# A change to a kernel

A Trainium2 kernel in raw Bass. Each change is traced through the code before it is run; then its result is given, and at the end why.

## The inputs

The reference program's inputs, by name, type and shape:

~~~text
L0_attn_x: float32 [8, 512, 128]
L0_attn_Wq: float32 [128, 128]
L0_attn_bq: float32 [128]
L0_attn_Wk: float32 [128, 128]
L0_attn_bk: float32 [128]
L0_attn_Wv: float32 [128, 128]
L0_attn_bv: float32 [128]
L0_attn_Wo: float32 [128, 128]
L0_attn_bo: float32 [128]
L0_ffn_W1: float32 [8, 128, 512]
L0_ffn_b1: float32 [8, 512]
L0_ffn_W2: float32 [8, 512, 128]
L0_ffn_b2: float32 [8, 128]
L0_ffn_Wr: float32 [128, 8]
L0_ffn_br: float32 [8]
L1_attn_Wq: float32 [128, 128]
L1_attn_Wk: float32 [128, 128]
L1_attn_Wv: float32 [128, 128]
L1_attn_Wo: float32 [128, 128]
L1_ffn_router_w: float32 [16, 128]
L1_ffn_router_b: float32 [16]
L1_ffn_w1: float32 [16, 128, 512]
L1_ffn_b1: float32 [16, 512]
L1_ffn_w2: float32 [16, 512, 128]
L1_ffn_b2: float32 [16, 128]
~~~

## The kernel

This version passes the check below. Parts that the changes do not touch are left out, as marked.

~~~python
from contextlib import ExitStack
import concourse.bass as bass
import numpy as np
from concourse import mybir
ALU = mybir.AluOpType
ACT = mybir.ActivationFunctionType
F32 = mybir.dt.float32
BF16 = mybir.dt.bfloat16
I32 = mybir.dt.int32
U32 = mybir.dt.uint32
AX_X = mybir.AxisListType.X
P = 128
D = 128
BATCHES, SEQ = 8, 512
TOKENS = BATCHES * SEQ
NT = TOKENS // P
GT = SEQ // P
NG = NT // GT
# ... lines 19 to 29 left out
PAIRS = 2 * TOKENS
# ... lines 31 to 55 left out
def constant_layout():
    at, out = 0, {}
    for name, n in [("ident", P), ("before", P), ("ones", P), ("tokid", NT), ("eoff", E1),
# ... lines 59 to 65 left out
def constants():
# ... lines 67 to 75 left out
    put("tokid", np.arange(NT)[None, :] * P + p[:, None])
# ... lines 77 to 101 left out
def build(nc, x_in, cst_in, w_in, ex0_in, ex1_in, out):
# ... lines 103 to 106 left out
    with ctx:
        def sb(name, shape, dt=F32):
            return ctx.enter_context(nc.sbuf_tensor(name, shape, dt))
        def sem(name):
            return ctx.enter_context(nc.semaphore(name))
        X = sb("X", [P, NT, D])
        CST = sb("CST", [P, CN])
        WT = sb("WT", [P, WN])
        BST = sb("BST", [P, NT, 6])
        LN = sb("LN", [P, 12, NT])
        MEAN, RSTD = LN[:, 0, :], LN[:, 1, :]
        YC = sb("YC", [P, 2, 2, GT, D])
        GATE = sb("GATE", [P, 2, NT])
# ... lines 120 to 154 left out
        PL = cv([2, GT, E1])
        MB = cv([2, GT, E1], BF16)
        SUM = cv([2, E1], BF16)
        SUMF = cv([E1])
        R1 = cv([20, NT])
        SLOT = cv([2, NT], U32)
        RE = cv([8, E0])
        ETF = cv([MOE[0]["tiles"]])
        ET = cv([MOE[0]["tiles"]], I32)
        TT = cv([MOE[0]["tiles"], E0])
        TW = cv([MOE[0]["tiles"], E0])
        TSF = cv([2, MOE[0]["tiles"]])
        TS = cv([MOE[0]["tiles"]], I32)
        CNT = cv([E0], I32)
        JT = cv([E0, 16])
        XRB = cv([2, 2, GT, ROW])
        RKB = cv([2, GT * E0])
        shared = cv.at
        XR = cv([2, NT, ROW])
        WE = cv([RING, WROW])
        XP = cv([RING, S1, ROW])
        XPT = cv([PAIR, S1 * P])
        HT = cv([PAIR, FC, S1 * P])
        YS = cv([RING, S1, D])
        IDF = cv([RING, 3, S1])
        ID = cv([RING, S1], U32)
        behind = cv.at
        cv = Carver()
        cv.at = shared
        YF = cv([2, NT, D])
        cv = Carver()
        cv.at = shared
        QS = cv([QK_RING, 4, SEQ], BF16)
        KS = cv([QK_RING, 4, SEQ], BF16)
        QH = cv([HI_RING, 2, SEQ], BF16)
        KH = cv([HI_RING, 2, SEQ], BF16)
        PT = cv([2, 4, GT, SEQ])
        VA = cv([V_RING * GT, HEADS, HD + 1])
        MX = cv([2, 4, GT])
        NMB = cv([4 * GT], BF16)
        NMF = cv([2, 4 * GT])
        NMT = cv([P], BF16)
        OT = cv([SEQ])
        RD = cv([GT, 4])
        AO = cv([GT, D])
        AT = cv([SEQ])
        QF = cv([2, SEQ])
        QT = cv([2, SEQ])
        QR = cv([2, SEQ])
        QP = cv([PARTS, 2, SEQ], BF16)
        cv = Carver()
        cv.at = behind
        LQM = cv([2, SEQ])
        LQE = cv([2, SEQ])
        LQF = cv([2, SEQ])
        LKM = cv([2, GT, D])
        LKE = cv([2, GT, D])
        LKF = cv([2, GT, D])
        LV = cv([2, GT, D + 1])
        BD = cv([2, D + HEADS])
        LRD = cv([2, GT, HEADS])
        LDN = cv([2, GT, HEADS])
        LAO = cv([2, GT, D])
        LAT = cv([2, SEQ])
        ZERO = sb("ZERO", [P, S0, ROW])
        ones_bf = sb("ones_bf", [P, P], BF16)
        before_bf = sb("before_bf", [P, P], BF16)
        BUFS = [nc.dram_tensor("dispatched0", (E0 * REGION + SPARE, ROW), F32).ap(),
                nc.dram_tensor("dispatched1", (E1 * REGION, ROW), F32).ap()]
        YK = nc.dram_tensor("expert_out", (PAIRS + SLOTS, D), F32).ap()
        QKD = nc.dram_tensor("qk_products", (BATCHES, 2, PRODUCTS, P, SEQ), BF16).ap()
        s_x = [sem(f"x_loaded{c}") for c in range(XCHUNKS)]
        s_cst, s_wt = sem("cst_loaded"), sem("weights_loaded")
        s_zero, s_cleared = sem("zeros_made"), sem("scratch_cleared")
        s_dve, s_pool_chain = sem("dve_step"), sem("pool_step")
        s_var, s_sd = sem("variance_ready"), sem("deviation_ready")
        s_xs, s_tr, s_xt = sem("xs_ready"), sem("xs_transposed"), sem("xt_ready")
        s_row = sem("rows_copied")
        s_batch = [sem(f"batch_dispatched{u}") for u in range(2)]
        s_stats, s_rk = sem("batch_stats_ready"), sem("ranks_copied")
        s_lg, s_lgc = sem("logits_done"), sem("logits_copied")
        s_gap, s_ex = sem("score_gap_ready"), sem("gap_exp_ready")
        s_sum = sem("choices_summed")
        s_mask, s_rank = sem("chosen_ready"), sem("ranks_done")
        s_counts, s_tiles, s_tails = sem("counts_done"), sem("tiles_ready"), sem("tails_cleared")
        s_slot, s_disp = sem("slots_ready"), sem("rows_dispatched")
        s_xp = [sem(f"tile_rows_in{r}") for r in range(RING)]
        s_we = [sem(f"expert_in{r}") for r in range(RING)]
        s_xpt, s_xpc = sem("tile_transposed"), sem("tile_copied")
        s_h, s_g = sem("hidden_done"), sem("gelu_done")
        s_y, s_yc = sem("y_done"), sem("y_copied")
        s_yo = [sem(f"y_scattered{r}") for r in range(RING)]
        s_yin = [sem(f"y_gathered{u}") for u in range(2)]
        s_comb = sem("group_combined")
        s_out = sem("out_stored")
        s_yl, s_ys = [sem(f"last_y_loaded{b}") for b in range(NG)], sem("last_y_scaled")
        s_proj, s_rope, s_rot = sem("projected"), sem("rope_read"), sem("qk_roped")
        s_hi, s_r1, s_mid, s_lo = sem("hi_part"), sem("rest1"), sem("mid_part"), sem("lo_part")
        s_qd = sem("qk_parts_stored")
        s_fv, s_fd, s_fn = sem("route_variance_ready"), sem("route_deviation_ready"), sem("route_scale_ready")
        s_fm, s_fx, s_ft = sem("route_rows_centred"), sem("route_rows_ready"), sem("route_rows_turned")
        s_fc, s_wr, s_rope_in = sem("route_rows_copied"), sem("router_loaded"), sem("rope_loaded")
        s_st1, s_rs1 = sem("front_stats_ready"), sem("front_rstd_ready")
        s_xs2, s_tr2, s_xt2 = sem("batch_rows_ready"), sem("batch_rows_transposed"), sem("batch_rows_copied")
        s_av0 = sem("av_bank_cleared")
        s_v7, s_d7 = sem("last_variance_ready"), sem("last_deviation_ready")
        s_v0, s_d0 = sem("first_variance_ready"), sem("first_deviation_ready")
        s_rot0, s_hi0, s_r10 = sem("first_half_roped"), sem("first_hi_half"), sem("first_rest1_half")
        s_mid0, s_lo0 = sem("first_mid_half"), sem("first_lo_half")
        s_va, s_fill = sem("v_copied"), sem("stack_filled")
        s_st = [sem(f"stack_in{r}") for r in range(QK_RING)]
        s_hi_in = [sem(f"upper_stack_in{r}") for r in range(HI_RING)]
        s_nmi = [sem(f"max_rows_in{r}") for r in range(QK_RING)]
        s_e, s_exp = sem("scores_done"), sem("exp_done")
        s_m, s_mr = sem("max_scores_done"), sem("max_done")
        s_nmf, s_nmp, s_nmt = sem("negmax_ready"), sem("negmax_transposed"), sem("negmax_copied")
        s_av, s_ot = sem("av_done"), sem("av_copied")
        s_tp, s_td = sem("av_transposed"), sem("av_normalised")
        s_ap, s_at, s_op, s_od = sem("ao_transposed"), sem("at_copied"), sem("wo_done"), sem("residual_done")
        s_lq, s_lqe, s_lqf = sem("lin_q_done"), sem("lin_q_exp"), sem("lin_q_ready")
        s_lk, s_lke, s_lkf = sem("lin_kv_done"), sem("lin_k_exp"), sem("lin_k_ready")
        s_lv, s_kv, s_bd = sem("lin_v_ready"), sem("kv_done"), sem("kv_masked")
        s_ln, s_lao, s_la, s_lat = sem("lin_num_done"), sem("lin_out_ready"), sem("lin_out_t"), sem("lin_at_copied")
        s_lo2, s_lres = sem("lin_wo_done"), sem("lin_residual_done")
        s_l1v, s_l1d, s_l1x = sem("lin_variance_ready"), sem("lin_deviation_ready"), sem("lin_rows_ready")
        s_l1t, s_l1c = sem("lin_rows_turned"), sem("lin_rows_copied")
        s_l2v, s_l2d, s_l2x = sem("next_variance_ready"), sem("next_deviation_ready"), sem("next_rows_ready")
        s_l2t, s_l2c = sem("next_rows_turned"), sem("next_rows_copied")
        s_l1m, s_l2m = sem("lin_rows_centred"), sem("next_rows_centred")
        s_lmin, s_pl = sem("negative_part_ready"), sem("ranks_read")
        block = ctx.enter_context(nc.Block())
        def ffn_of(L):
            return sum(k in (FFN0, FFN1) for k in SUBLAYERS[:L])
        FFNS = [k for k in SUBLAYERS if k in (FFN0, FFN1)]
        def moe_of(f):
            return MOE[0 if FFNS[f] == FFN0 else 1]
        def first_kind(f):
            return sum(k == FFN0 for k in FFNS[:f])
        TILES0 = [sum(moe_of(j)["tiles"] for j in range(f)) for f in range(len(FFNS) + 1)]
        def rounds(f, r):
            return len(range(r, moe_of(f)["tiles"], RING))
        def rounds0(f, r):
            return sum(rounds(j, r) for j in range(f))
        def scattered0(f, r):
            return sum(rounds(j, r) * moe_of(j)["S"] * 16 for j in range(f))
        def chunks_held(S):
            return 4 if S * P <= 512 else 2
        def hidden_chunk(S, q):
            n = chunks_held(S)
            at = 2048 // n * (q % n)
            return PS[:, at:at + S * P]
        def fused(L):
            return L == 0 or SUBLAYERS[L - 1] in (FFN0, FFN1) and SUBLAYERS[L] in FUSED
        def under_attention(L):
            return L > 0 and SUBLAYERS[L - 1] == ATTN
        def hidden_route(L):
            return L > 0 and SUBLAYERS[L - 1] in (ATTN, LINATTN)
        def rows0(L):
            return NG * sum(k in (ATTN, LINATTN) for k in SUBLAYERS[:L])
        def routed_before(L):
            return NG * sum(k in (FFN0, FFN1) and not hidden_route(j) for j, k in enumerate(SUBLAYERS[:L]))
        def batch(n):
            return 0 <= n < NG
        class Chain:
            def __init__(self, eng, s):
                self.eng, self.s, self.n = eng, s, 0
            def __call__(self, ins):
                ins.then_inc(self.s, 1)
                self.n += 1
                self.eng.wait_ge(self.s, self.n)
            def many(self, *all_ins):
# ... lines 326 to 330 left out
        def _(sp):
            xs, n = x_in.rearrange("(t p) d -> p t d", p=P), NT // XCHUNKS
# ... lines 333 to 347 left out
            def fetch(L, i, u):
                f = ffn_of(L)
                src = YK[0:PAIRS, :].rearrange("(k t p) c -> p k t c", k=2, p=P)
                if not (isinstance(i, int) and i == 0):
                    sp.wait_ge(s_comb, i * 2 + (f * NG + u - 1))
                for k in range(2):
                    sp.dma_start(YC[:, u, k], src[:, k, bass.ds(i * (2 * GT) + u * GT, GT), :])\
# ... lines 355 to 359 left out
            def moe(L):
# ... lines 361 to 392 left out
                else:
                    sp.wait_ge(s_disp, 16 * 2 * NT * sum(k in (FFN0, FFN1) and not under_attention(j)
# ... lines 395 to 408 left out
                        load(i, RING + c)
                for c in range(RING * (whole + 1), tiles):
                    load(0, c)
                for r in range(RING):
                    sp.wait_ge(s_yo[r], scattered0(f + 1, r))
                if L + 1 < len(SUBLAYERS):
                    fetch(L, 0, 0)
                    fetch(L, 0, 1)
            def linear(L):
                fetches(L - 1)
            def attention(L):
                def store_queries(b, n):
                    sp.dma_start(QKD[b, 0, PARTS * n:PARTS * n + PARTS].rearrange("a r t -> r a t"),
                                 QP[:, :, 0, :]).then_inc(s_qd, 16)
                def store_keys(b, n):
                    sp.dma_start(QKD[b, 1, PARTS * n:PARTS * n + PARTS].rearrange("a r t -> r a t"),
                                 QP[:, n, 1, :].unsqueeze(1).to_broadcast((P, PARTS, SEQ))).then_inc(s_qd, 16)
                def store(b):
                    sp.wait_ge(s_lo, b)
                    for n in range(PARTS):
                        store_queries(b, n)
                        store_keys(b, n)
                def store_first():
                    sp.wait_ge(s_lo0, 1)
                    for n in range(PARTS):
                        store_queries(0, n)
                    sp.wait_ge(s_lo0, 2)
                    for n in range(PARTS):
                        store_keys(0, n)
                def load(G):
                    b, g, r, z = G // 4, G % 4, G % QK_RING, G % HI_RING
                    q, k = [QKD[b, w].rearrange("a (d h) t -> (a d) (h t)", h=HEADS) for w in range(2)]
                    own = slice(4 * g * SEQ, 4 * (g + 1) * SEQ)
                    upper = slice((4 * g + 2) * SEQ, 4 * (g + 1) * SEQ)
                    if G >= HI_RING:
                        sp.wait_ge(s_m, 8 * (G - HI_RING) + 8)
                    if G >= QK_RING:
                        sp.wait_ge(s_e, 16 * (G - QK_RING) + 16)
                    sp.dma_start(QS[0:QK_ROWS, r].rearrange("r h t -> r (h t)"), q[:, own]).then_inc(s_st[r], 16)
                    sp.dma_start(KS[0:QK_ROWS, r].rearrange("r h t -> r (h t)"), k[:, own]).then_inc(s_st[r], 16)
                    sp.dma_start(QH[HALF:P, z].rearrange("r h t -> r (h t)"), q[0:HALF, upper]).then_inc(s_hi_in[z], 16)
                    sp.dma_start(KH[HALF:P, z].rearrange("r h t -> r (h t)"), k[0:HALF, upper]).then_inc(s_hi_in[z], 16)
                def max_rows(G):
                    r = G % QK_RING
                    sp.wait_ge(s_nmt, G + 1)
                    for k in range(2):
                        sp.dma_start(QS[M_ROW + k:M_ROW + k + 1, r].rearrange("o h (a t) -> o (h a) t", t=P),
                                     NMT[16 * k:16 * k + 16, :]).then_inc(s_nmi[r], 16)
                sp.wait_ge(s_fill, 2)
                for G in range(-EARLY, GROUPS):
                    b, g = G // 4, G % 4
                    if 0 <= G + 3 < GROUPS:
                        if g == 1:
                            sp.wait_ge(s_qd, STORES * (b + 2))
                        load(G + 3)
                    if 0 <= G + 1 < GROUPS:
                        max_rows(G + 1)
                    if g == 0 and 2 <= b + 2 < NG:
                        fetch(L - 1, (b + 2) // 2, b % 2)
                    if G == -4:
                        store_first()
                    elif g == 0 and batch(b + 1):
                        store(b + 1)
            for L, kind in enumerate(SUBLAYERS):
                if kind in (FFN0, FFN1):
                    moe(L)
                elif kind == ATTN:
                    attention(L)
                else:
                    linear(L)
            L = len(SUBLAYERS) - 1
            res = out.rearrange("(t p) d -> p t d", p=P)
            src = YK[0:PAIRS, :].rearrange("(k t p) c -> p k t c", k=2, p=P)
            for b in range(NG):
                cols = slice(b * GT, b * GT + GT)
                sp.dma_start(YF[:, 0, cols], src[:, 0, cols, :]).then_inc(s_yl[b], 16)
            for b in range(NG):
                cols = slice(b * GT, b * GT + GT)
                sp.wait_ge(s_comb, NG * ffn_of(L) + b + 1)
                sp.dma_start(res[:, cols, :], X[:, cols, :]).then_inc(s_out, 16)
            sp.wait_ge(s_out, 16 * NG)
        @block.gpsimd
        def _(pool):
            nc.gpsimd.memset(ZERO[:, :, :], 0.0).then_inc(s_zero, 1)
            chain = Chain(pool, s_pool_chain)
            def moe(L):
                f = ffn_of(L)
                m, T0 = moe_of(f), TILES0[ffn_of(L)]
                S, tiles = m["S"], m["tiles"]
                buf = BUFS[0 if S == S0 else 1]
                if S == S1:
                    pool.wait_ge(s_cleared, CLEARED)
                for t in range(0 if hidden_route(L) else NT):
                    if t % GT == 0:
# ... lines 503 to 508 stand in the diff
                    pool.wait_ge(s_zero, 1)
                    pool.wait_ge(s_disp, 16 * 2 * NT)
                    pool.memset(QS[64:STACK], 0.0).then_inc(s_fill, 1)
                    pool.memset(KS[64:STACK], 1.0).then_inc(s_fill, 1)
                def scatter(i, c):
                    tau, r = i * RING + c, c % RING
                    pool.wait_ge(s_yc, T0 + tau + 1)
                    pool.nop(nofuse=True)
                    for s in range(S):
                        pool.indirect_dma_start(YK, bass.IndirectOffsetOnAxis(ap=ID[:, r, s:s + 1], axis=0),
                                                YS[:, r, s, :], None).then_inc(s_yo[r], 16)
                whole = tiles // RING
                for i in range(0, whole):
                    for c in range(RING):
                        scatter(i, c)
                for c in range(RING * whole, tiles):
                    scatter(0, c)
            def linear(L):
                f = ffn_of(L + 1)
                pool.wait_ge(s_l1v, 1)
                chain(pool.memset(LN[:, 7, :], -0.5))
                def deviation_of(b, s_in, s_out):
                    a = [LN[:, k, b * GT:b * GT + GT] for k in range(12)]
                    pool.wait_ge(s_in, b + 1)
                    chain(pool.tensor_tensor(a[9], a[6], a[7], ALU.pow))
                    chain(pool.tensor_tensor(a[10], a[9], a[9], ALU.mult))
                    chain(pool.tensor_tensor(a[11], a[10], a[6], ALU.mult))
                    chain(pool.tensor_scalar(a[10], a[11], -0.5, 1.5, ALU.mult, ALU.add))
                    pool.tensor_tensor(a[1], a[9], a[10], ALU.mult).then_inc(s_out, 1)
                def dispatch(r, half):
                    pool.wait_ge(s_row, NG * f + r + 1)
                    pool.wait_ge(s_slot, NG * f + r + 1)
                    for j in range(2 * half, 2 * half + 2):
                        t = r * GT + j
                        for k in range(2):
                            pool.indirect_dma_start(BUFS[1], bass.IndirectOffsetOnAxis(ap=SLOT[:, k, t:t + 1], axis=0),
                                                    XR[:, k, t, :], None).then_inc(s_disp, 16)
                for i in range(-2, NG + 2):
                    if batch(i - 2):
                        dispatch(i - 2, 0)
                    if batch(i + 2):
                        deviation_of(i + 2, s_l1v, s_l1d)
                    if batch(i - 2):
                        dispatch(i - 2, 1)
                    if batch(i):
                        deviation_of(i, s_l2v, s_l2d)
            def attention(L):
                def deviations(b):
                    cols = slice(b * GT, b * GT + GT)
                    pool.wait_ge(s_st1, b + 1)
                    deviation(cols).then_inc(s_rs1, 1)
                def rotate(b):
                    pool.wait_ge(s_rope, 4 * b + 4)
                    pool.tensor_tensor(QF[:, :, :], QF[:, :, :], QT[:, :, :], ALU.add).then_inc(s_rot, 1)
                    pool.wait_ge(s_hi, b)
                    pool.tensor_tensor(QR[:, :, :], QF[:, :, :], QP[:, 0], ALU.subtract).then_inc(s_r1, 1)
                    pool.wait_ge(s_mid, b)
                    pool.tensor_tensor(QP[:, 2], QR[:, :, :], QP[:, 1], ALU.subtract).then_inc(s_lo, 1)
                pool.wait_ge(s_fill, 2)
                pool.wait_ge(s_st1, 1)
                chain(pool.memset(LN[:, 7, :], -0.5))
                chain(pool.memset(SUM[:, 0], 0.0))
                for b in range(-EARLY // 4, NG):
                    if batch(b - 2):
                        route_rows(L + 1, b - 2)
                    if batch(b + 1) and b + 1 > 0:
                        rotate(b + 1)
                    if batch(b - 3):
                        route_slots(L + 1, b - 3)
                        send_rows(L + 1, b - 3, 0, 3)
                    if batch(b + 2) and b + 2 > 0:
                        deviations(b + 2)
# ... lines 581 to 590 left out
            def deviation(cols):
                me, m2e, mo, m2o = [BST[:, cols, k] for k in (1, 2, 4, 5)]
                a = [LN[:, k, cols] for k in range(12)]
# ... lines 594 to 606 left out
            def route_tags(L, r):
                f, u, cols = ffn_of(L), r % 2, slice(r * GT, r * GT + GT)
                if r >= 2:
                    pool.wait_ge(s_batch[u], 16 * 2 * GT * (r // 2))
                for k in range(2):
                    chain(pool.tensor_scalar(XRB[:, u, k, :, D], cst("tokid")[:, cols],
                                             TAG * (f + 1) + k * TOKENS, None, ALU.add))
            def route_rows(L, r):
                f, u, t0 = ffn_of(L), r % 2, r * GT
                cols = slice(t0, t0 + GT)
                rows = XRB[:, u]
                pool.wait_ge(s_stats, r + 1)
                chain(deviation(cols))
# ... lines 620 to 629 left out
            def route_slots(L, r):
                f, u, E = ffn_of(L), r % 2, E0
                cols = slice(r * GT, r * GT + GT)
# ... lines 633 to 650 left out
                chain(pool.tensor_tensor(R1[:, 9:11, cols].unsqueeze(3), PL[:, :, :, 12:13], PL[:, :, :, 13:14],
                                         ALU.add))
                pool.tensor_copy(SLOT[:, :, cols], R1[:, 9:11, cols]).then_inc(s_slot, 1)
# ... lines 654 to 669 left out
        def _(act):
            def route(L):
                f, z = ffn_of(L), routed_before(L)
                def root(b):
                    cols = slice(b * GT, b * GT + GT)
                    act.wait_ge(s_fv, z + b + 1)
                    act.activation(LN[:, 7, cols], LN[:, 6, cols], ACT.Sqrt).then_inc(s_fd, 1)
# ... lines 677 to 738 left out
            def attention(L):
# ... lines 740 to 764 left out
                def last_deviation():
                    cols = slice((NG - 1) * GT, NG * GT)
                    act.wait_ge(s_v7, 1)
                    act.activation(LN[:, 8, cols], LN[:, 6, cols], ACT.Sqrt).then_inc(s_d7, 1)
# ... lines 769 to 832 left out
                    act.wait_ge(s, b + 1)
                    for j in range(GT):
                        t = b * GT + j
                        ins = act.activation(rows[:, j, 0:D], X[:, t, :], ACT.Identity, bias=LN[:, 8, t:t + 1])
                    ins.then_inc(s_mid, 1)
                def scale(rows, b, s_mid, s_in, s_out):
                    act.wait_ge(s_mid, b + 1)
                    act.wait_ge(s_in, b + 1)
                    for j in range(GT):
                        t = b * GT + j
                        ins = act.activation(rows[:, j, 0:D], rows[:, j, 0:D], ACT.Identity, scale=RSTD[:, t:t + 1])
                    ins.then_inc(s_out, 1)
                def front_centre(b):
                    if b >= 2:
                        act.wait_ge(s_l1t, b - 1)
                    centre(XS[:, b % 2], b, s_l1v, s_l1m)
                def front_scale(b):
                    scale(XS[:, b % 2], b, s_l1m, s_l1d, s_l1x)
                def front_rows(b):
                    act.wait_ge(s_l1t, b + 1)
                    if b > 0:
                        act.wait_ge(s_lk, b)
                    act.activation(XT[:, 0, :], bank(0), ACT.Copy).then_inc(s_l1c, 1)
                def features(b):
                    u = b % 2
                    kv = PS[:, 1024:2048].rearrange("p (a b) -> p a b", a=GT)
                    act.wait_ge(s_lq, b + 1)
                    if b >= 2:
                        act.wait_ge(s_lqf, b - 1)
                    act.activation(LQM[:, u], bank(1), ACT.Relu, scale=-1.0).then_inc(s_lmin, 1)
                    act.wait_ge(s_lk, b + 1)
                    if b >= 2:
                        act.wait_ge(s_kv, b - 1)
                    act.activation(LV[:, u, :, 0:D], kv[:, :, D:2 * D], ACT.Copy).then_inc(s_lv, 1)
                    act.activation(LKM[:, u], kv[:, :, 0:D], ACT.Relu, scale=-1.0).then_inc(s_lmin, 1)
                    act.wait_ge(s_lmin, 2 * b + 2)
                    act.activation(LQE[:, u], LQM[:, u], ACT.Exp, scale=-1.0).then_inc(s_lqe, 1)
                    act.activation(LKE[:, u], LKM[:, u], ACT.Exp, scale=-1.0).then_inc(s_lke, 1)
                def out_rows(b):
                    act.wait_ge(s_la, b + 1)
                    act.activation(LAT[:, b % 2], bank(7), ACT.Copy).then_inc(s_lat, 1)
                def batch_centre(r):
                    centre(XR[:, 0, r * GT:r * GT + GT], r, s_l2v, s_l2m)
                def batch_scale(r):
                    scale(XR[:, 0, r * GT:r * GT + GT], r, s_l2m, s_l2d, s_l2x)
                def batch_rows(r):
                    act.wait_ge(s_l2t, r + 1)
                    if r > 0:
                        act.wait_ge(s_lg, NG * f + r)
                    act.activation(XT[:, 1, :], bank(0), ACT.Copy).then_inc(s_l2c, 1)
                def second_rows(r):
                    act.wait_ge(s_l2x, r + 1)
                    act.activation(XR[:, 1, r * GT:r * GT + GT, 0:D], XR[:, 0, r * GT:r * GT + GT, 0:D], ACT.Copy)\
                       .then_inc(s_row, 1)
                for i in range(-2, NG + 1):
                    if batch(i + 1):
                        front_rows(i + 1)
                    if batch(i - 1):
                        batch_centre(i - 1)
                        batch_scale(i - 1)
                        batch_rows(i - 1)
                        second_rows(i - 1)
                    if batch(i):
                        out_rows(i)
                    if batch(i + 1):
                        features(i + 1)
                    if batch(i + 2):
                        front_centre(i + 2)
                        front_scale(i + 2)
            def second_experts(L):
                f = ffn_of(L)
                src = YK[0:PAIRS, :].rearrange("(k t p) c -> p k t c", k=2, p=P)
                for r in range(RING):
                    act.wait_ge(s_yo[r], scattered0(f + 1, r))
                for b in range(NG):
                    cols = slice(b * GT, b * GT + GT)
                    act.dma_start(YF[:, 1, cols], src[:, 1, cols, :]).then_inc(s_yl[b], 16)
                for b in range(NG):
                    act.wait_ge(s_yl[b], 32)
                    for t in range(b * GT, b * GT + GT):
                        ins = act.activation(YF[:, 1, t, :], YF[:, 1, t, :], ACT.Identity, scale=GATE[:, 1, t:t + 1])
                    ins.then_inc(s_ys, 1)
            for L, kind in enumerate(SUBLAYERS):
                if kind in (FFN0, FFN1):
                    moe(L)
                elif kind == ATTN:
                    attention(L)
                else:
                    linear(L)
            second_experts(len(SUBLAYERS) - 1)
        @block.tensor
        def _(pe):
            pe.wait_ge(s_cst, 16)
            def route(L):
                f, z = ffn_of(L), routed_before(L)
                E = moe_of(f)["E"]
                wr = wt("r0" if SUBLAYERS[L] == FFN0 else "r1")
                def turn_rows(b):
                    pe.wait_ge(s_fx, z + b + 1)
                    if b >= 2:
                        pe.wait_ge(s_fc, z + b - 1)
                    for j in range(GT):
                        mm = pe.transpose(bank(b % 2, P * j, P * j + P), XR[:, 0, b * GT + j, 0:D], ident)
                    mm.then_inc(s_ft, 1)
                def logits(b):
                    u = b % 2
                    pe.wait_ge(s_fc, z + b + 1)
                    if b >= 2:
                        pe.wait_ge(s_lgc, NG * f + b - 1)
                    for j in range(GT):
                        mm = pe.matmul(bank(2 + u, E * j, E * j + E), XT[:, u, P * j:P * j + P], wr,
                                       start=True, stop=True)
                    mm.then_inc(s_lg, 1)
                def ranks(b):
                    u = b % 2
                    pe.wait_ge(s_mask, NG * f + b + 1)
                    m_ = MB[:, u].rearrange("p a b -> p (a b)")[:, 0:GT * E]
                    pe.matmul(bank(4 + u, 0, GT * E), before_bf[:, :], m_, start=True, stop=False)
                    for j in range(GT - 1):
                        pe.matmul(bank(4 + u, E * (j + 1), E * GT).rearrange("p (a b) -> p a b", b=E), ones_bf[:, :],
                                  m_[:, E * j:E * j + E].unsqueeze(1).to_broadcast((P, GT - 1 - j, E)),
                                  start=False, stop=False)
                    pe.matmul(bank(4 + u, 0, GT * E).rearrange("p (a b) -> p a b", b=E), ones_bf[:, :],
                              SUM[:, u, 0:E].unsqueeze(1).to_broadcast((P, GT, E)), start=False, stop=True)\
                      .then_inc(s_rank, 1)
                turn_rows(0)
                if L == 0:
                    pe.wait_ge(s_wr, 16)
                logits(0)
                ranks(0)
                turn_rows(1)
                logits(1)
                for b in range(1, NG):
                    if b + 1 < NG:
                        turn_rows(b + 1)
                        logits(b + 1)
                    ranks(b)
                if L == 0:
                    pe.wait_ge(s_wt, 16)
            def moe(L):
                f = ffn_of(L)
                m, T0 = moe_of(f), TILES0[ffn_of(L)]
                E, S, tiles = m["E"], m["S"], m["tiles"]
                N = S * P
                if not hidden_route(L):
                    route(L)
                if S == S0:
                    pe.wait_ge(s_sum, first_kind(f) + 1)
                    pe.matmul(bank(6, 0, E), ones_bf[:, :], SUM[:, 0, 0:E], start=True, stop=True).then_inc(s_counts, 1)
                    pe.wait_ge(s_tiles, first_kind(f) + 1)
                pe.wait_ge(s_slot, NG * (f + 1))
                def turn(i, c):
                    tau, r = i * RING + c, c % RING
                    pe.wait_ge(s_xp[r], i * 16 + 16 * (rounds0(f, r) + c // RING + 1))
                    if not (isinstance(i, int) and i == 0 and c == 0):
# ... lines 988 to 1243 left out
                        pe.wait_ge(s_lres, b)
                    for j in range(GT):
                        mm = pe.transpose(bank(7, P * j, P * j + P), LAO[:, b % 2, j, :], ident)
                    mm.then_inc(s_la, 1)
                def project(b):
                    pe.wait_ge(s_lat, b + 1)
                    for j in range(GT):
                        mm = pe.matmul(bank(7, P * j, P * j + P), LAT[:, b % 2, P * j:P * j + P], wt("lo"),
                                       start=True, stop=True)
                    mm.then_inc(s_lo2, 1)
                def turn_rows(r):
                    pe.wait_ge(s_l2x, r + 1)
                    pe.wait_ge(s_l1c, min(r + 3, NG))
                    for j in range(GT):
                        mm = pe.transpose(bank(0, P * j, P * j + P), XR[:, 0, r * GT + j, 0:D], ident)
                    mm.then_inc(s_l2t, 1)
                def logits(r):
                    pe.wait_ge(s_l2c, r + 1)
                    if r + 1 < NG:
                        pe.wait_ge(s_bd, r + 2)
                    else:
                        pe.wait_ge(s_pl, r)
                    for j in range(GT):
                        mm = pe.matmul(bank(4, E1 * j, E1 * j + E1), XT[:, 1, P * j:P * j + P], wt("r1"),
                                       start=True, stop=True)
                    mm.then_inc(s_lg, 1)
                def ranks(r):
                    pe.wait_ge(s_mask, NG * f + r + 1)
                    m_ = MB[:, r % 2].rearrange("p a b -> p (a b)")
                    pe.matmul(bank(4, 0, GT * E1), before_bf[:, :], m_, start=True, stop=False)
                    for j in range(GT - 1):
                        pe.matmul(bank(4, E1 * (j + 1), E1 * GT).rearrange("p (a b) -> p a b", b=E1), ones_bf[:, :],
                                  m_[:, E1 * j:E1 * j + E1].unsqueeze(1).to_broadcast((P, GT - 1 - j, E1)),
                                  start=False, stop=False)
                    pe.matmul(bank(4, 0, GT * E1).rearrange("p (a b) -> p a b", b=E1), ones_bf[:, :],
                              SUM[:, r % 2].unsqueeze(1).to_broadcast((P, GT, E1)), start=False, stop=True)\
                      .then_inc(s_rank, 1)
                for i in range(-1, NG + 1):
                    if batch(i + 1):
                        turn_front(i + 1)
                    if batch(i):
                        sums(i)
                    if batch(i - 1):
                        turn_rows(i - 1)
                    if batch(i):
                        numerators(i)
                    if batch(i - 1):
                        logits(i - 1)
                    if batch(i + 1):
                        queries(i + 1)
                    if batch(i):
                        turn_out(i)
                    if batch(i + 1):
                        keys_values(i + 1)
                    if batch(i):
                        project(i)
                    if batch(i - 1):
                        ranks(i - 1)
            for L, kind in enumerate(SUBLAYERS):
                if kind in (FFN0, FFN1):
                    moe(L)
                elif kind == ATTN:
                    attention(L)
                else:
                    linear(L)
        @block.vector
        def _(dve):
            chain = Chain(dve, s_dve)
            def group_stats(t0):
                for j in range(GT):
                    ins = dve.bn_stats(BST[:, bass.ds(t0 + j, 1), :].rearrange("p a b -> p (a b)"),
                                       X[:, bass.ds(t0 + j, 1), :].rearrange("p a b -> p (a b)"))
                return ins
            def combine_last(L):
                f = ffn_of(L)
                for b in range(NG):
                    dve.wait_ge(s_yl[b], 32)
                    for t in range(b * GT, b * GT + GT):
                        ins = dve.scalar_tensor_tensor(out=X[:, t, :], in0=YF[:, 0, t, :], scalar=GATE[:, 0, t:t + 1],
                                                       in1=X[:, t, :], op0=ALU.mult, op1=ALU.add)
                    chain(ins)
                    dve.wait_ge(s_ys, b + 1)
                    xb = X[:, b * GT:b * GT + GT, :]
                    dve.tensor_tensor(xb, xb, YF[:, 1, b * GT:b * GT + GT, :], ALU.add).then_inc(s_comb, 1)
            def normalise(L, i, u, *waits):
                for s, n in waits:
                    dve.wait_ge(s, n)
                for j in range(GT):
                    t = i * (2 * GT) + (GT * u + j)
                    ins = dve.tensor_scalar(XS[:, u, j, :], X[:, bass.ds(t, 1), :].rearrange("p a b -> p (a b)"),
                                            MEAN[:, bass.ds(t, 1)], RSTD[:, bass.ds(t, 1)],
                                            ALU.subtract, ALU.mult)
                ins.then_inc(s_xs, 1)
            def route(L):
                f, z = ffn_of(L), routed_before(L)
                E = moe_of(f)["E"]
                combining = L > 0 and SUBLAYERS[L - 1] in (FFN0, FFN1)
                def gather(b, k):
                    g = f - 1
                    if not combining:
                        return
                    if k == 0:
                        dve.wait_ge(s_yin[b % 2], 32 * (NG // 2 * g + b // 2 + 1))
                    for j in range(GT):
                        t = b * GT + j
                        ins = dve.scalar_tensor_tensor(out=X[:, t, :], in0=YC[:, b % 2, k, j, :],
                                                       scalar=GATE[:, k, t:t + 1], in1=X[:, t, :],
                                                       op0=ALU.mult, op1=ALU.add)
                    if k == 0:
                        chain(ins)
                    else:
                        ins.then_inc(s_comb, 1)
                        dve.wait_ge(s_comb, NG * g + b + 1)
                def moments(b):
                    t0 = b * GT
                    a = [LN[:, k, t0:t0 + GT] for k in range(12)]
                    if L == 0:
                        dve.wait_ge(s_x[b], 16)
                    chain(group_stats(t0))
                    chain.many(*[dve.bn_aggr(LN[:, 0:10:9, t], BST[:, t, :]) for t in range(t0, t0 + GT)])
                    dve.tensor_scalar(a[8], a[0], -1.0, None, ALU.mult)
                    dve.tensor_scalar(a[6], a[9], LN_EPS, None, ALU.add).then_inc(s_fv, 1)
                def newton(b):
                    a = [LN[:, k, b * GT:b * GT + GT] for k in range(12)]
                    dve.wait_ge(s_fd, z + b + 1)
                    chain(dve.reciprocal(a[9], a[7]))
                    chain(dve.tensor_tensor(a[10], a[9], a[9], ALU.mult))
                    chain(dve.tensor_tensor(a[11], a[10], a[6], ALU.mult))
                    chain(dve.tensor_scalar(a[10], a[11], -0.5, 1.5, ALU.mult, ALU.add))
                    dve.tensor_tensor(a[1], a[9], a[10], ALU.mult).then_inc(s_fn, 1)
                lg = LG[:, :, 0:E]
                w = [RT[k][:, :, 0:E] for k in range(3)]
                oh = [OH[:, k, :, 0:E] for k in range(2)]
                rb = wt("rb0" if SUBLAYERS[L] == FFN0 else "rb1").rearrange("p (a b) -> p a b", a=GT)
                eoff = cst("eoff")[:, 0:E].unsqueeze(1).to_broadcast((P, GT, E))
                region = cst("region")[:, 0:E].unsqueeze(1).to_broadcast((P, GT, E))
                def choose(b):
                    u, n, cols = b % 2, NG * f + b + 1, slice(b * GT, b * GT + GT)
                    R = [R1[:, k, cols] for k in range(4)]
                    def best(k, scores):
                        chain(dve.tensor_reduce(R[k], scores, AX_X, ALU.max))
                        chain(dve.tensor_tensor(w[0], scores, R[k].unsqueeze(2).to_broadcast((P, GT, E)),
                                                ALU.is_equal))
                        chain(dve.tensor_tensor(w[1], w[0], eoff, ALU.mult))
                        chain(dve.tensor_reduce(R[2 + k], w[1], AX_X, ALU.min))
                        chain(dve.tensor_tensor(oh[k], eoff, R[2 + k].unsqueeze(2).to_broadcast((P, GT, E)),
                                                ALU.is_equal))
                    dve.wait_ge(s_lg, n)
                    dve.tensor_tensor(lg, bank(2 + u, 0, GT * E).rearrange("p (a b) -> p a b", a=GT), rb, ALU.add)\
                       .then_inc(s_lgc, 1)
                    dve.wait_ge(s_lgc, n)
                    best(0, lg)
                    chain(dve.scalar_tensor_tensor(out=w[2], in0=oh[0], scalar=NEG, in1=lg,
# ... lines 1397 to 1403 left out
                def place(b):
                    u, cols = b % 2, slice(b * GT, b * GT + GT)
# ... lines 1406 to 1410 left out
                    chain(dve.tensor_reduce(R1[:, 9:11, cols], PL[:, :, :, 0:E], AX_X, ALU.add))
                    dve.tensor_copy(SLOT[:, :, cols], R1[:, 9:11, cols]).then_inc(s_slot, 1)
# ... lines 1413 to 1426 left out
                    dve.tensor_copy(before_bf[:, :], cst("before"))
# ... lines 1428 to 1540 left out
            def attention(L):
# ... lines 1542 to 1559 left out
                def norm_first():
                    cols = slice(0, GT)
                    a = [LN[:, k, cols] for k in range(12)]
# ... lines 1563 to 1651 left out
                def choose(r, part, bk=7):
                    E, u, n = E0, r % 2, NG * ffn_of(L + 1) + r + 1
                    cols = slice(r * GT, r * GT + GT)
# ... lines 1655 to 1657 left out
                    R = [R1[:, k, cols] for k in range(4)]
# ... lines 1659 to 1739 left out
            def linear(L):
# ... lines 1741 to 1807 left out
                def choose(r):
                    u, n, cols = r % 2, NG * f + r + 1, slice(r * GT, r * GT + GT)
                    R = [R1[:, k, cols] for k in range(4)]
# ... lines 1811 to 1831 left out
                def place(r):
                    n, cols = NG * f + r + 1, slice(r * GT, r * GT + GT)
# ... lines 1834 to 1839 left out
                    chain(dve.tensor_reduce(R1[:, 9:11, cols], PL[:, :, :, 0:E], AX_X, ALU.add))
                    dve.tensor_copy(SLOT[:, :, cols], R1[:, 9:11, cols]).then_inc(s_slot, 1)
# ... lines 1842 to 1915 left out
~~~

## The check

Each version is built for the chip and then run in the instruction-level simulator with its race detector on. The run must end, and the outputs must be finite and agree with the reference within bounds. A version can fail by a data race, a semaphore race, a deadlock, NaN or inf, wrong values, a read of memory that it has not written, or a refusal by the build. The simulator fills memory that was never written with NaN and refuses most reads of bytes that still belong to an earlier tile.

## Change 1, to the kernel above

~~~diff
--- before.py
+++ after.py
@@ -503,6 +503,9 @@
                         pool.wait_ge(s_row, NG * f + t // GT + 1)
                         pool.wait_ge(s_slot, NG * f + t // GT + 1)
                     for k in range(2):
+                        n = 2 * t + k
+                        if n % 4 == 0 and n > 0:
+                            pool.wait_ge(s_disp, 16 * (2 * NT * (f > 0) + n - 1))
                         pool.indirect_dma_start(buf, bass.IndirectOffsetOnAxis(ap=SLOT[:, k, t:t + 1], axis=0),
                                                 XR[:, k, t, :], None).then_inc(s_disp, 16)
                 if L == 0:
~~~

### Trace

1. There is one hunk, in `moe` on the gpsimd queue, inside `for t` / `for k in range(2)`. It adds `n = 2 * t + k` and, when `n % 4 == 0 and n > 0`, `pool.wait_ge(s_disp, 16 * (2 * NT * (f > 0) + n - 1))` ahead of the indirect DMA. No buffer, bank, shape or index changes. Only `s_disp` is newly read by this queue at these points.

2. Constants: TOKENS = 8 * 512 = 4096, NT = 32, GT = 4, so t runs 0 to 31 when `hidden_route(L)` is false, and n runs 0 to 63. Each DMA carries `.then_inc(s_disp, 16)`, so one such layer adds 16 * 64 = 1024.

3. First trips at f = 0. n = 0 skips the wait, and n = 0, 1, 2, 3 are issued. At t = 2, k = 0, n = 4 and the wait is for 16 * 3 = 48. Four DMAs are outstanding by then, worth 64. Middle trip: at n = 32 the wait is for 496 with 512 issued. Last trip: n = 60 waits for 944 with 960 issued. Every target sits one DMA below what has been issued.

4. Can the queue hang on this? The wait at n needs 16 * (n - 1), and 16 * n worth of increments are already issued ahead of it on the same queue, whose completion depends on nothing later. `s_row` and `s_slot` are waited for earlier, at `t % GT == 0`, and n a multiple of 4 with t = 4 falls just after such a wait. At f = 0 no cycle forms.

5. Is the base right at f > 0? `2 * NT * (f > 0)` adds 64 DMAs, i.e. 1024. The printed `if L == 0:` block waits for `16 * 2 * NT`, which matches one full earlier layer on `s_disp`. The value of SUBLAYERS is left out, so whether other layers also fed `s_disp` before is not settled. A larger real count would only make the wait weaker; the f = 0 case does not depend on it.

6. Does the wait have one meaning? At n = 4, does 48 say that DMAs 0, 1 and 2 have landed? The Trainium skill's page on DMA states that a DMA runs over up to 16 engines which finish independently, each posting +1, and that when DMAs in flight share a semaphore a threshold can be passed by a later DMA's early completions. Here 48 out of 64 can be made of DMAs 0, 1, 2 complete; or of 12 increments from each of the four; or of DMAs 1, 2, 3 complete. Nothing printed holds DMA 3 back until 0 to 2 have finished: between n = 0 and n = 3 no wait on `s_disp` stands. So different sets of increments can meet the wait.

7. Could issue order on the one gpsimd queue settle it? The same page says that DMAs through one engine are pipelined and that nothing orders them across the 16 engines. Issue order therefore does not close it.

8. How do the neighbouring waits on this semaphore differ? `pool.wait_ge(s_disp, 16 * 2 * NT)` at L == 0 asks for 1024 once all 64 are issued, so only the complete set meets it. The sync queue's printed `s_disp` target likewise counts whole layers of `16 * 2 * NT`. The `s_batch[u]` wait asks for whole batches too. The new target is the first printed one here that stops short of everything already issued.

9. Does data depend on the ambiguity? The next DMA reads `XR[:, k, t, :]` and `SLOT`, both held by `s_row` and `s_slot`, and the new wait guards no buffer that is reused. Values and memory ordering are thus untouched: the later full wait of 1024 still protects the `QS` memset. No data race, NaN or wrong value follows.

10. Are the operands legal? `n` and the target are Python integers, since t and f are, so the wait takes an ordinary constant, and no space grows.

11. Weighing: deadlock, data and build closed. What stands is the wait at n = 4 for 48 among 64 in-flight increments, repeated at every fourth n. It is present in the first non-hidden layer on every schedule, and it is a matter of the semaphore's meaning, which the check counts as a failure even where no byte is misread. The forecast is a semaphore race on `s_disp`; the remaining doubt is whether the detector treats one queue's DMAs as ordered.

Verdict before the run: it fails with a semaphore race (chance of passing: 17 in 100).

### Result

The version failed with a semaphore race.

~~~text
SemaphoreRace: Pool (I-3025) waits for semaphore $135 rows_dispatched >= 48, which can be met by Pool (I-3013) (incremented it to 16), Pool (I-3016) (incremented it to 32), Pool (I-3019) (incremented it to 48) and also by Pool (I-3016) (incremented it to 32), Pool (I-3019) (incremented it to 48), Pool (I-3022) (incremented it to 64): on hardware the wait may pass after either.
~~~

## Trying a fix

Step 6 found it: at n = 4 the wait on $135 rows_dispatched asks for 48, and the message's two sets are DMAs 0, 1, 2 (I-3013, I-3016, I-3019) and DMAs 1, 2, 3 (I-3016, I-3019, I-3022). The added `n - 1` has to become `n`, counting every DMA issued.

~~~diff
--- before.py
+++ after.py
@@ -506,5 +506,7 @@
                         n = 2 * t + k
                         if n % 4 == 0 and n > 0:
-                            pool.wait_ge(s_disp, 16 * (2 * NT * (f > 0) + n - 1))
+                            before = sum(k_ in (FFN0, FFN1) and not under_attention(j)
+                                         for j, k_ in enumerate(SUBLAYERS[:L]))
+                            pool.wait_ge(s_disp, 16 * (2 * NT * before + n))
                         pool.indirect_dma_start(buf, bass.IndirectOffsetOnAxis(ap=SLOT[:, k, t:t + 1], axis=0),
                                                 XR[:, k, t, :], None).then_inc(s_disp, 16)
~~~

At n = 4 the target becomes 64, which needs all four issued DMAs in full, and DMA 4 is issued only after the wait; the same holds up to n = 60 with 960. The base now counts earlier layers as the printed sync wait does, so it does not rest on `f > 0`. A base too high would deadlock a later layer, but that is unlikely. All counted increments are issued beforehand, so no cycle forms, and no memory or values change. Chance of passing: 93 in 100.

The patched version passed the check.

The run confirms that a target equal to all issued increments ends the ambiguity; the patched version was not run on a chip. It cures the fault but gives up an overlap: with the target one DMA short, earlier DMAs, and not only the fourth of a group, could still be in flight when the wait passed, and now none is. The rewritten base is partly a guess, since the sync wait's range and `SUBLAYERS` are left out, and no run tested it apart from `n`.

## Why change 1 failed

A target short of everything in flight on one semaphore does not say which DMA is complete. The message decides the case, and the Trainium skill's DMA page supports it: DMAs that share a semaphore finish independently, engine by engine, and a later one's increments can fill the count.

Before the change no wait stood inside the `for k` loop, and the wait at `L == 0` asked for the whole layer. A chip run was not made.

The trace in hindsight. The forecast was right, and step 6 decided it; step 7 rightly refused issue order as an answer. At n = 32 the target was 16 * 31 = 496 with 512 issued, and at n = 60 it was 16 * 59 = 944 with 960 issued.

Step 5 rests on the left-out `SUBLAYERS`, and the message, which shows a wait for 48, does not bear on the base at f > 0. Step 11's doubt, "whether the detector treats one queue's DMAs as ordered", is settled for this wait: it does not take the increments of these in-flight DMAs on the shared semaphore as ordered. Step 9's finding agrees with the report, which names no data race, and the patched version passed.

To carry over. When a throttle wait is added on a semaphore that several in-flight DMAs increment, compare its target with everything issued to that semaphore so far: a target one DMA short can be met by different sets, even when all DMAs come from one queue. It is safe only where the uncounted DMA's increments are ordered after the wait, or after the increments that the wait counts, as when that DMA is issued only once the counted ones have been waited for.
